# A change to a kernel

A Trainium2 kernel in raw Bass. Each change is traced through the code before it is run; then its result is given, and at the end why.

## The inputs

From the reference program:

~~~python
kernel_name = 'mk_vit_tower_postln_d2_tok_img512_r4_1fc5e0'
~~~

The reference program's inputs, by name, type and shape:

~~~text
x: float32 [32, 3, 96, 96]
L0_tok_W_main: float32 [64, 768]
L0_tok_b_main: float32 [64]
L0_tok_W_sx: float32 [16, 768]
L0_tok_b_sx: float32 [16]
L0_tok_W_sy: float32 [16, 768]
L0_tok_b_sy: float32 [16]
L0_tok_ln_g: float32 [128]
L0_tok_ln_b: float32 [128]
L0_attn_ke_w1: float32 [128, 128]
L0_attn_ke_b1: float32 [128]
L0_attn_ke_w2: float32 [128, 64]
L0_attn_ke_b2: float32 [64]
L0_attn_qe_w1: float32 [128, 128]
L0_attn_qe_b1: float32 [128]
L0_attn_qe_w2: float32 [128, 64]
L0_attn_qe_b2: float32 [64]
L0_attn_amp_w: float32 [128, 64]
L0_attn_amp_b: float32 [64]
L0_attn_v_w: float32 [128, 128]
L0_attn_v_b: float32 [128]
L0_attn_ln_g: float32 [128]
L0_attn_ln_b: float32 [128]
L0_attn_out_w: float32 [128, 128]
L0_attn_out_b: float32 [128]
L0_ffn_gamma: float32 [128]
L0_ffn_beta: float32 [128]
L0_ffn_Wd: float32 [64, 128, 128]
L0_ffn_spline_bases: float32 [64, 128, 16]
L0_ffn_spline_slopes: float32 [64, 128, 16]
L0_ffn_Wu: float32 [64, 128, 128]
L0_ffn_scale: float32 [64]
L1_attn_W_qkvb: float32 [1544, 128]
L1_attn_W_o: float32 [128, 512]
L1_attn_ln_g: float32 [128]
L1_attn_ln_b: float32 [128]
L1_ffn_gate_w: float32 [8, 128]
L1_ffn_w1: float32 [8, 512, 128]
L1_ffn_w2: float32 [8, 128, 512]
L1_ffn_w3: float32 [8, 512, 128]
L1_ffn_sw1: float32 [512, 128]
L1_ffn_sw2: float32 [128, 512]
~~~

## The kernel

This version passes the check below. Parts that the changes do not touch are left out, as marked.

~~~python
from contextlib import ExitStack
import concourse.bass as bass
from concourse import mybir
from concourse.alu_op_type import AluOpType as ALU
F32 = mybir.dt.float32
BF16 = mybir.dt.bfloat16
I32 = mybir.dt.int32
U8 = mybir.dt.uint8
ACT = mybir.ActivationFunctionType
X = mybir.AxisListType.X
D = 128
NIMG, NPATCH = 32, 36
TI = 11
PI = 3 * NPATCH
NI = TI * PI
NT = 9
N = NT * 128
IMG = 12 * 12
KF = 96
NBLK = (NIMG + 1) * IMG
CH = 396
EPS = 1e-5
PI32 = 3.1415927410125732
BELOW1 = 0.99999994
E0, E1 = 64, 8
GRID = 16
NH, HD = 8, 64
INNER = 512
# ... lines 29 to 31 left out
TILES9 = [(0, 4), (4, 8), (8, 9)]
# ... lines 33 to 35 left out
ROWS = ["tok_g", "tok_b", "v_b", "out_b", "l1_g", "l1_b"]
# ... lines 37 to 43 left out
CAT, NCONST = places()
def vit_kernel(nc, A, out, stop=99, dbg=None):
    with ExitStack() as ctx:
        def sb(name, shape, dt=F32):
            return ctx.enter_context(nc.sbuf_tensor(name, shape, dt))
        cst = sb("cst", [128, NCONST])
        C = {n: cst[:, a:b] for n, (a, b) in CAT.items()}
        rows = sb("rows", [128, len(ROWS) * 128])
        R = {n: rows[:, i * 128:(i + 1) * 128] for i, n in enumerate(ROWS)}
# ... lines 53 to 55 left out
        regA = sb("regA", [128, 2 * NBLK])
# ... lines 57 to 64 left out
        sw1, sw2 = regW[:, 3 * W1:3 * W1 + INNER], regW[:, 3 * W1 + INNER:3 * W1 + 2 * INNER]
        gate = sb("gate", [128, E1])
        tokw = sb("tokw", [KF, 8 * 256])
        attw = sb("attw", [128, 7 * 128])
        qkvw = sb("qkvw", [128, 3 * 512 + 8])
        wo = sb("wo", [128, 4 * 128])
        B = [sb(f"B{i}", [128, NI if i < 4 else N + 128]) for i in range(6)]
        HA = sb("HA", [128, TI, 128])
        HB = sb("HB", [128, TI, 128])
        stats = sb("stats", [128, TI, 6])
        mv = sb("mv", [128, TI, 2])
        rstd = sb("rstd", [128, TI])
        mhalf = sb("mhalf", [128, TI])
        zb = sb("zb", [128, 512], BF16)
# ... lines 79 to 92 left out
        pos = sb("pos", [128, NT])
        ohs = sb("ohs", [128, N], BF16)
# ... lines 95 to 101 stand in the diff
        B5u = regA[:, 8192:8192 + N + 128]
        picked = regA[:, 0:2 * N].rearrange("p (v n) -> p v n", v=2)
        def heads(t):
            return t[:, 0:NH * 128].rearrange("p (h f) -> p h f", h=NH)
        feat = regA[:, 0:4096].rearrange("p (v h f) -> p v h f", v=2, h=16)
        featT = regA[:, 4096:8192].rearrange("p (h v f) -> p h v f", h=NH, v=2)
        vals = regA[:, 8192:8704].rearrange("p (h e) -> p h e", h=NH)
        outs = regA[:, 8704:9216].rearrange("p (h e) -> p h e", h=NH)
        relus = regW[:, 13312:13312 + 16 * 130].rearrange("p (h f) -> p h f", h=16)
        xT = regW[:, 4096:4096 + N]
# ... lines 112 to 116 left out
        ww, n2t = heads(sb("ww", [128, NH * 128])), heads(sb("n2t", [128, NH * 128]))
# ... lines 118 to 122 left out
        hscs = sb("hscs", [128, 2, 6, NH])
        beta = sb("beta", [128, NT, NH])
        gs = regA[:, 0:4 * N]
# ... lines 126 to 131 stand in the diff
        S = {}
        def sems(*names):
            for n in names:
                S[n] = ctx.enter_context(nc.semaphore(n))
        sems("in_const", "in_tok", "in_blocks0", "in_blocks1", "in_blocks2", "in_wd", "in_wu", "in_att", "in_tab", "in_qkv", "in_ffn", "in_ffn2", "stored")
        sems("dve_step", "act_step", "pool_step", "consts_made", "pads_zero", "var_ready", "rstd_ready")
# ... lines 138 to 144 stand in the diff
             "n_ps", "n_done", "w_done", "n2_ps", "n2_done", "a_ps", "a_done", "n4_done", "x_ps", "x8_done", "e_ps", "m_ps", "m_done", "masks_done", "grams_copied", "e_done",
             "d_done", "t_ps", "o_ps", "o_done", "ot_ps", "ot_done", "y_ps", "y_done", "l1_step", "rv_done", "scales_done")
        sems("h3_ready", "h3T_ready", "gate_ps", "s1_ps", "s1_used", "sh_ps", "up_ps", "silu_done", "up_used", "g_done",
             "y1_ps", "y1_copied", "ov_up_ready", "ov_down_ready", "ffn_wd_used", "h3T_ps", "top_ready", "wtop_exp", "es_copied")
# ... lines 149 to 160 left out
        def post(ins, name):
            ins.then_inc(S[name], 1)
            count[name] = count.get(name, 0) + 1
        def done(eng, ins, name):
            post(ins, name)
            eng.wait_ge(S[name], count[name])
# ... lines 167 to 185 left out
        def _(sp):
            def load(dst, src, name):
                sp.dma_start(dst, src).then_inc(S[name], 16)
# ... lines 189 to 202 left out
            sp.wait_ge(S["tok_ps"], 3)
            load(tab[0:E0, :], A["tab"], "in_tab")
            load(tab[E0:128, :], A["tab"], "in_tab")
            if stop > 3:
                sp.wait_ge(S["win_ps"], 2 * (HG + LG))
                for dst, n in ((w1, "w1"), (sw1, "sw1"), (sw2, "sw2")):
                    load(dst, A[n], "in_ffn")
                sp.wait_ge(S["y_done"], NT - 1)
                sp.wait_ge(S["v_ps"], NT)
                sp.wait_ge(S["masks_done"], 4 * NT)
                load(w3, A["w3"], "in_ffn2")
                load(w2, A["w2"], "in_ffn2")
            if stop < 5:
                for n, v in (("in_wd", 16), ("in_wu", 16), ("in_att", 16), ("in_tab", 32), ("in_qkv", 48)):
                    sp.wait_ge(S[n], v)
            if stop == 1:
                sp.wait_ge(S["h0_ready"], 1)
                sp.dma_start(dbg[0:PI, :], HA[0:PI, :, :].rearrange("p a b -> p (a b)")).then_inc(S["stored"], 16)
            elif stop == 2:
# ... lines 222 to 234 stand in the diff
        def _(pe):
            I = C["ident"]
# ... lines 237 to 340 left out
            def route_and_sort(E, r, dup, src, meanwhile=lambda n: None):
# ... lines 342 to 359 left out
                for j in range(NT):
                    if j == 3:
# ... lines 362 to 364 left out
                        nc.tensor.matmul(ps[0:NOV, o:o + E], late.to_broadcast([E, NOV]), C["triI"][0:E, 0:E], start=True, stop=True)
                        nc.tensor.matmul(ps[0:NOV, o + 64:o + 64 + E], late.to_broadcast([E, NOV]), tri, start=True, stop=True)
                        nc.tensor.matmul(ps[0:NOV, o + 128:o + 128 + E], last_slot.to_broadcast([E, NOV]), I[0:E, 0:E],
# ... lines 368 to 370 left out
                    if j == 6:
                        pe.wait_ge(S["pair_cols"], r + 1)
                        for c in range(2):
# ... lines 374 to 380 stand in the diff
                                                B[1 + j % 2][:, g * 384:(g + 1) * 384], start=(j == 0), stop=(j == NT - 1))
                    post(last, "perm_used")
            def position_rows(o):
                for j in range(NT):
# ... lines 385 to 404 stand in the diff
                    a = g - HG if late_group else g // 2
                    first_window = g * GRP if late_group else up * E0 // 2 + a * GRP
                    at = window_starts(pe, first_window, GRP)
                    if a >= 2 or p > 0:
                        if up:
                            pe.wait_ge(S["upper_copied"], (p * HG + a - 1) * GRP)
                        else:
                            pe.wait_ge(S["win_copied"], (p * (HG + LG) + a - 1) * GRP)
                    if g == 2 * HG:
                        pe.wait_ge(S["ov0_ready"], p + 1)
# ... lines 415 to 428 left out
            pe.wait_ge(S["sorted_ready"], 1)
# ... lines 430 to 435 left out
            for g in range(GRID):
                for c in range(3):
                    if 4 <= n < 7:
                        pe.wait_ge(S["first_cells"], n - 3)
# ... lines 440 to 452 left out
            expert_windows(wu, ov_wu, 1)
# ... lines 454 to 462 stand in the diff
                for i in range(4):
# ... lines 464 to 467 left out
            def queries_keys(j):
# ... lines 469 to 472 left out
                mm(QK_BANK * 512 + 512, x, qkvw[:, 512:1024], 512).then_inc(S["qk_ps"], 1)
            def values(j):
                if j:
                    gram_bank_free(j - 1, 3)
                mm(V_BANK * 512, xT[:, j * 128:(j + 1) * 128], qkvw[:, 1024:1536], 512).then_inc(S["v_ps"], 1)
# ... lines 478 to 501 left out
            def turn_n(j, h):
                wait_tile(pe, j)("nt_done", 2 * h + 2)
                per_half(h, lambda hd, i: nc.tensor.transpose(ps[:, N_BANK[h] * 512 + i * 128:N_BANK[h] * 512 + (i + 1) * 128],
                                                              nt[j % 2][:, hd, :], I)).then_inc(S["n_ps"], 1)
            def square(j, h):
# ... lines 507 to 512 left out
                per_half(h, lambda hd, i: mm(b * 512 + i * 128, nt[j % 2][:, hd, :], nn[:, hd, :])).then_inc(S["n2_ps"], 1)
            def second_factor(j, h):
# ... lines 515 to 519 left out
                per_half(h, lambda hd, i: mm(b * 512 + i * 128, n2t[:, hd, :], n2[:, hd, :])).then_inc(S["a_ps"], 1)
            def third_factor(j, h):
# ... lines 522 to 524 left out
                per_half(h, lambda hd, i: mm(X_BANK[h] * 512 + i * 128, n2t[:, hd, :], ww[j % 2][:, hd, :])).then_inc(S["x_ps"], 1)
            def below(j, h):
# ... lines 527 to 529 left out
                per_half(h, lambda hd, i: mm(M_BANK[h] * 512 + i * 128, ct[j % 2][:, hd, :], nn[:, hd, :])).then_inc(S["m_ps"], 1)
            def solve_first(j, h):
# ... lines 532 to 534 left out
                per_half(h, lambda hd, i: mm(E_BANK[h] * 512 + i * 64, nn[:, hd, :], rhs_v[j % 2][:, hd, :], 64)).then_inc(S["e_ps"], 1)
            def substitute(j, h, r):
# ... lines 537 to 543 left out
                per_half(h, lambda hd, i: mm(T_BANK[2 * r + h] * 512 + i * 64, below_T[:, hd, :], known[:, hd, 0:64], 64)).then_inc(S["t_ps"], 1)
            def outputs(j, h):
# ... lines 546 to 548 left out
                per_half(h, lambda hd, i: mm(O_BANK[h] * 512 + i * 65, smm[j % 2][:, hd, :], delta[:, hd, :], 65)).then_inc(S["o_ps"], 1)
# ... lines 550 to 560 left out
                last.then_inc(S["y_ps"], 1)
            def both(piece, *args):
# ... lines 563 to 583 stand in the diff
                    gram(0, h // 2 - 1)
            gram(0, 3)
            queries_keys(1)
            for j in range(NT):
# ... lines 588 to 606 left out
                outputs_T(j)
# ... lines 608 to 620 stand in the diff
            shared = iter([(c, g) for c in range(4) for g in range(3)])
            def shared_up(count_):
                for _ in range(count_):
                    c, g = next(shared)
                    n = 3 * c + g
# ... lines 626 to 632 stand in the diff
            shared_up(3)
            pe.wait_ge(S["pairs_ready"], 2)
            position_rows(0)
            pe.wait_ge(S["in_ffn2"], 32)
            pe.wait_ge(S["sorted_ready"], 2)
            pe.wait_ge(S["posrow_ready"], 2)
            def up(k):
# ... lines 640 to 643 left out
                if k >= E1:
                    pe.wait_ge(S["ov_up_ready"], k - E1 + 1)
# ... lines 646 to 651 left out
            def down(k):
# ... lines 653 to 655 left out
                if k >= E1:
                    pe.wait_ge(S["ov_down_ready"], k - E1 + 1)
# ... lines 658 to 667 left out
            down(E1 + NOV - 1)
            pe.wait_ge(S["y1_copied"], E1 + NOV)
            columns_to_rows(1)
            for t in range(NT):
                for c in range(4):
                    last = nc.tensor.matmul(ps[:, t * 128:(t + 1) * 128], gs[:, c * N + t * 128:c * N + (t + 1) * 128],
# ... lines 674 to 680 stand in the diff
            for c in range(3):
                act.wait_ge(S["tok_ps"], c + 1)
# ... lines 683 to 720 left out
            nc.scalar.activation(tab_hi, tab, ACT.Copy).then_inc(S["tab_high"], 1)
            for g, (a, b) in enumerate(TILES4):
# ... lines 723 to 726 left out
                post(nc.scalar.activation(B[1][:, a * PI:b * PI], ps[:, o:o + (b - a) * PI], ACT.Identity,
                                          scale=Cc["ln_g"], bias=Cc["ln_b"]), "job_used")
# ... lines 729 to 744 left out
            for g, (a, b) in enumerate(TILES9):
                o = consume(J["z1T"] + g)
                post(nc.scalar.activation(sgT[:, a * 128:b * 128], ps[:, o:o + (b - a) * 128], ACT.Sign,
                                          scale=Cc["gamma"], bias=Cc["beta"]), "job_used")
            act.wait_ge(S["tab_rest"], 1)
            nc.scalar.activation(tab_hi[E0:128, :], tab[E0:128, :], ACT.Copy)
            nc.scalar.activation(tab_lo, tab[0:E0, :], ACT.Copy).then_inc(S["tab_low"], 1)
# ... lines 752 to 754 left out
            def copy_windows(p):
                for g in range(HG + LG):
                    if g == HG and p == 1:
                        posrow(0, 2048)
                    if g == HG:
                        act.wait_ge(S["merged"], p + 1)
                    at = window_starts(act, g * GRP if g < HG else E0 + (g - HG) * GRP, GRP)
                    act.wait_ge(S["win_ps"], p * (HG + LG) + g + 1)
                    for i in range(GRP):
                        o = (g % 2) * 512 + i * 128
                        ins = nc.scalar.activation(B[5][:, bass.ds(at[i], 128)], ps[:, o:o + 128], ACT.Copy)
# ... lines 766 to 774 stand in the diff
                                      scale=Cc["gamma"], bias=Cc["beta"]), "sorted_ready")
            copy_windows(0)
            done(act, nc.scalar.activation(B[5][:, 0:N], B[5][:, 0:N], ACT.Sigmoid), "hn_ready")
            post(nc.scalar.activation(B[2][:, 0:N], B[5][:, 0:N], ACT.Copy, scale=float(GRID)), "u_ready")
            for c in range(3):
                act.wait_ge(S["tab_ps"], c + 1)
                o = c * 1024
                post(nc.scalar.activation(picked[:, :, c * 384:(c + 1) * 384],
                                          ps[:, o:o + 1024].rearrange("p (v n) -> p v n", v=2)[:, :, 0:384], ACT.Copy), "first_cells")
            act.wait_ge(S["cell_ready"], 1)
            for g in range(1, GRID):
                if g >= 3:
                    act.wait_ge(S["tab_used"], 3 * (g - 2))
                post(nc.scalar.activation(masks[:, g % 2, :], B[1][:, 0:N], ACT.Relu, bias=C["from_cell"][:, g:g + 1]), "mask_ready")
# ... lines 789 to 794 stand in the diff
                w = wait_tile(act, j)
                w("qk_ps", 1)
# ... lines 797 to 800 left out
                nc.scalar.activation(relus[:, :, 0:2], qk[:, :, 62:64], ACT.Relu, scale=-1.0)
                nc.scalar.activation(relus[:, :, 66:130], qk, ACT.Relu, scale=-1.0).then_inc(S["relu_done"], 1)
            def values(j):
# ... lines 804 to 807 left out
                nc.scalar.activation(vals, ps[:, V_BANK * 512:(V_BANK + 1) * 512].rearrange("p (h e) -> p h e", h=NH),
                                     ACT.Copy).then_inc(S["vb_done"], 1)
            def features_T(j, h):
                wait_tile(act, j)("ft_ps", h + 1)
                o = FT_BANK[h] * 512
# ... lines 813 to 822 stand in the diff
                if q >= 2:
                    w("masks_done", q - 1)
# ... lines 825 to 832 stand in the diff
                    copy_grams(0, h // 2 - 1)
            copy_grams(0, 3)
            relu_parts(1)
            for j in range(NT):
# ... lines 837 to 853 left out
                for h in range(2):
                    w("e_ps", h + 1)
                    nc.scalar.activation(first[:, 4 * h:4 * h + 4, :], bank(E_BANK[h], 256).rearrange("p (h e) -> p h e", h=4),
                                         ACT.Copy).then_inc(S["e_done"], 1)
# ... lines 858 to 869 left out
                nc.scalar.activation(outT, bank(OT_BANK), ACT.Copy).then_inc(S["ot_done"], 1)
                if f + 1 < NT:
# ... lines 872 to 886 stand in the diff
            act.wait_ge(S["top_ready"], 1)
# ... lines 888 to 915 left out
        def _(pool):
            done(pool, nc.gpsimd.memset(mhalf[:], -0.5), "pool_step")
            nc.gpsimd.memset(zb[:], 0.0).then_inc(S["consts_made"], 1)
            nc.gpsimd.memset(oneb[:], 1.0).then_inc(S["consts_made"], 1)
            def inv_sqrt(n, p, t):
                pool.wait_ge(S["var_ready"], n)
                post(nc.gpsimd.tensor_tensor(rstd[0:p, 0:t], rstd[0:p, 0:t], mhalf[0:p, 0:t], ALU.pow), "rstd_ready")
# ... lines 923 to 927 left out
            nc.gpsimd.memset(B5u, 0.0).then_inc(S["upper_ready"], 1)
# ... lines 929 to 934 left out
            nc.gpsimd.tensor_tensor(tab, tab, tab_hi, ALU.subtract).then_inc(S["tab_rest"], 1)
            pool.wait_ge(S["tab_low"], 1)
            post(nc.gpsimd.tensor_tensor(tab_lo, tab[0:E0, :], tab_lo, ALU.subtract), "tab_split")
# ... lines 938 to 941 left out
            for w, dst in ((wd, ov_wd), (wu, ov_wu)):
# ... lines 943 to 949 stand in the diff
                wait_tile(pool, j)("nt_done", 2 * h + 2)
                nc.gpsimd.tensor_tensor(ww[j % 2][:, 4 * h:4 * h + 4, :], C["ident"].unsqueeze(1).to_broadcast([128, 4, 128]),
                                        nt[j % 2][:, 4 * h:4 * h + 4, :], ALU.subtract).then_inc(S["w_done"], 1)
            def gram_masks(j, q):
                wait_tile(pool, j)("grams_copied", q + 1)
                two = slice(2 * q, 2 * q + 2)
                nc.gpsimd.tensor_tensor(ct[j % 2][:, two, :], grams[:, q % 2, :, 0:128],
# ... lines 957 to 975 stand in the diff
                done(dve, ins, "dve_step")
            def norm(src, dst, p, t, n, stats_done=False):
                if not stats_done:
                    for i in range(t):
                        last = nc.vector.bn_stats(stats[0:p, i, :], src[0:p, i, :])
                    step(last)
                for i in range(t):
                    last = nc.vector.bn_aggr(mv[0:p, i, :], stats[0:p, i, :])
                step(last)
                post(nc.vector.tensor_scalar(rstd[0:p, 0:t], mv[0:p, 0:t, 1], EPS, None, ALU.add), "var_ready")
                dve.wait_ge(S["rstd_ready"], n)
                for i in range(t):
                    last = nc.vector.tensor_scalar(dst[0:p, i, :], src[0:p, i, :], mv[0:p, i, 0:1], rstd[0:p, i:i + 1],
                                                   ALU.subtract, ALU.mult)
                return last
            def over_tiles(row, p, t):
                return row[0:p, :].unsqueeze(1).to_broadcast([p, t, 128])
            def affine(buf, p, t, g, b, name):
                step(nc.vector.tensor_tensor(buf[0:p, 0:t, :], buf[0:p, 0:t, :], over_tiles(g, p, t), ALU.mult))
                done(dve, nc.vector.tensor_tensor(buf[0:p, 0:t, :], buf[0:p, 0:t, :], over_tiles(b, p, t), ALU.add), name)
            dve.wait_ge(S["in_const"], 64)
            nc.vector.tensor_copy(trib[:], C["triS"]).then_inc(S["consts_made"], 1)
            for c in range(3):
                dve.wait_ge(S["tok_own"], c + 1)
                own = B[1][:, c * CH:(c + 1) * CH]
# ... lines 1001 to 1075 left out
            done(dve, norm(HB, HA, 128, NT, 4), "z1_ready")
            dve.wait_ge(S["key_ps"], 1)
            step(nc.vector.tensor_tensor(key[:], ps[:, 0:NT * E0].rearrange("p (t e) -> p t e", e=E0),
                                         C["keybias"].unsqueeze(1).to_broadcast([128, NT, E0]), ALU.add))
            step(nc.vector.tensor_reduce(kmax[:], key[:], X, ALU.max))
            step(nc.vector.tensor_tensor(oh[:, :, 0, :], key[:], kmax[:].unsqueeze(2).to_broadcast([128, NT, E0]), ALU.is_equal))
            done(dve, nc.vector.tensor_copy(oh[:, :, 1, :], oh[:, :, 0, :]), "oh_ready")
            step(nc.vector.tensor_tensor(key[:], oh[:, :, 0, :], scale_row[:].unsqueeze(1).to_broadcast([128, NT, E0]), ALU.mult))
# ... lines 1084 to 1090 stand in the diff
            def route(E, r, dup, weight):
                M = dup * E
                dve.wait_ge(S["rank_ps"], r + 1)
                done(dve, nc.vector.tensor_copy(small[0:M, 0:1], ps[0:M, 1024:1025]), "cnt_ready")
                dve.wait_ge(S["start_ps"], r + 1)
                step(nc.vector.tensor_copy(small[0:M, 1:2], ps[0:M, 1536:1537]))
                step(nc.vector.tensor_tensor(small[0:M, 2:3], small[0:M, 1:2], small[0:M, 0:1], ALU.add))
# ... lines 1098 to 1120 left out
                step(nc.vector.tensor_scalar(small[0:NOV, 8:9], small[0:NOV, 12:13], 1.0, 0.0, ALU.subtract, ALU.max))
                done(dve, nc.vector.tensor_scalar(small[0:NOV, 9:10], small[0:NOV, 8:9], float(weight), None, ALU.mult), "pair_cols")
# ... lines 1123 to 1126 left out
                done(dve, nc.vector.tensor_copy(ovx[0:1, :], ps[0:1, 512:512 + NOV]), "pairs_ready")
                if r == 0:
# ... lines 1129 to 1141 stand in the diff
                    at = window_starts(dve, E0 // 2 + g * GRP, GRP)
                    dve.wait_ge(S["upper_ps"], p * HG + g + 1)
                    for i in range(GRP):
                        o = (2 + g % 2) * 512 + i * 128
                        done(dve, nc.vector.tensor_copy(B5u[:, bass.ds(at[i], 128)], ps[:, o:o + 128]), "upper_copied")
                dve.wait_ge(S["win_copied"], (p * (HG + LG) + HG) * GRP)
                post(nc.vector.copy_predicated(B[5][:, 0:N], upper[:], B5u[:, 0:N]), "merged")
            step(nc.vector.tensor_scalar(upper[:], C["slot"], srow[:, E0 // 2:E0 // 2 + 1], None, ALU.is_ge))
            dve.wait_ge(S["upper_ready"], 1)
# ... lines 1151 to 1155 left out
            dve.wait_ge(S["u_ready"], 1)
            step(nc.vector.tensor_tensor(fl, lp, u, ALU.is_gt))
            done(dve, nc.vector.tensor_tensor(fl, lp, fl, ALU.subtract), "cell_ready")
            step(nc.vector.scalar_tensor_tensor(lp, fl, float(GRID - 1), u, ALU.min, ALU.subtract))
            dve.wait_ge(S["first_cells"], 3)
            n = 0
            for g in range(1, GRID):
                m = masks[:, g % 2, :]
                dve.wait_ge(S["mask_ready"], g)
                for c in range(3):
# ... lines 1166 to 1169 left out
                    src = ps[:, o:o + 1024].rearrange("p (v n) -> p v n", v=2)[:, :, 0:384]
                    dst = picked[:, :, c * 384:(c + 1) * 384]
                    post(nc.vector.copy_predicated(dst, m[:, c * 384:(c + 1) * 384].unsqueeze(1).to_broadcast([128, 2, 384]), src), "tab_used")
                    n += 1
            dve.wait_ge(S["tab_used"], n)
# ... lines 1175 to 1187 stand in the diff
            def own(ins):
                own_steps[0] += 1
                ins.then_inc(S["l1_step"], 1)
                dve.wait_ge(S["l1_step"], own_steps[0])
# ... lines 1192 to 1200 left out
            def feature_sums(j, v):
                if v == 0:
                    wait_tile(dve, j)("prod_done", 1)
                return nc.vector.tensor_reduce(sums[:] if v == 0 else srow[:, 0:16], feat[:, v], X, ALU.add, apply_absolute_value=True)
            def head_scales(j):
                hsc = hscs[:, j % 2]
                own(nc.vector.tensor_tensor(sums[:], sums[:], srow[:, 0:16], ALU.add))
                sq, sk = sums[:, 0:8], sums[:, 8:16]
# ... lines 1209 to 1214 stand in the diff
            def gram(j, q):
                wait_tile(dve, j)("grams_copied", q + 1)
                g = bank(GRAM_BANK[q]).rearrange("p (h f) -> p h f", h=2)
                for i in range(2):
                    hd = 2 * q + i
                    last = nc.vector.scalar_tensor_tensor(nt[j % 2][:, hd, :], g[:, i, 0:128], hscs[:, j % 2, 2, hd:hd + 1],
                                                          C["maskN"], ALU.mult, ALU.mult)
                last.then_inc(S["nt_done"], 1)
# ... lines 1223 to 1228 stand in the diff
            head_scales(0)
            for q in range(4):
                gram(0, q)
            for j in range(NT):
# ... lines 1233 to 1248 left out
                for h in range(2):
                    w("m_ps", h + 1)
                    nc.vector.tensor_tensor(below_T[:, 4 * h:4 * h + 4, :], bank(M_BANK[h]).rearrange("p (h f) -> p h f", h=4),
                                            per_head(hsc[:, 2, :], h, 128), ALU.mult).then_inc(S["m_done"], 1)
# ... lines 1253 to 1256 left out
                for r in range(3):
                    for h in range(2):
# ... lines 1259 to 1261 left out
                        nc.vector.tensor_tensor(delta[:, 4 * h:4 * h + 4, 0:64], first[:, 4 * h:4 * h + 4, :],
                                                bank(T_BANK[2 * r + h], 256).rearrange("p (h e) -> p h e", h=4),
# ... lines 1264 to 1269 stand in the diff
                if f < NT:
                    gram(f, 3)
                for h in range(2):
                    w("o_ps", h + 1)
                    o = bank(O_BANK[h], 260).rearrange("p (h e) -> p h e", h=4)
                    hs_ = slice(4 * h, 4 * h + 4)
                    own(nc.vector.scalar_tensor_tensor(hsc[:, 4, hs_], o[:, :, 64], 8.0, hsc[:, 3, hs_], ALU.mult, ALU.add))
                    own(nc.vector.reciprocal(hsc[:, 5, hs_], hsc[:, 4, hs_]))
# ... lines 1278 to 1288 stand in the diff
            lg = key[:, :, 0:E1]
            step(nc.vector.tensor_copy(lg, ps[:, 1536:1536 + NT * E1].rearrange("p (t e) -> p t e", e=E1)))
            step(nc.vector.tensor_reduce(kmax[:], lg, X, ALU.max))
            done(dve, nc.vector.tensor_tensor(wtop[:], kmax[:], kmax[:], ALU.subtract), "top_ready")
            step(nc.vector.tensor_tensor(lg, lg, kmax[:].unsqueeze(2).to_broadcast([128, NT, E1]), ALU.is_equal))
            step(nc.vector.tensor_tensor(lg, lg, C["prefer"].unsqueeze(1).to_broadcast([128, NT, E1]), ALU.mult))
            step(nc.vector.tensor_reduce(kmax[:], lg, X, ALU.max))
            done(dve, nc.vector.tensor_tensor(oh[:, :, 0, 0:E1], lg, kmax[:].unsqueeze(2).to_broadcast([128, NT, E1]), ALU.is_equal), "oh_ready")
# ... lines 1297 to 1303 left out
            for k in range(E1 + NOV):
                if E1 <= k + 1 < E1 + NOV:
                    dve.wait_ge(S["up_ps"], k)
                    for v, w in enumerate((w1, w3)):
                        last = nc.vector.tensor_copy(ov1[:, (k + 1) % 2, v, :], w[:, bass.ds(places[k + 1 - E1], INNER)])
                    post(last, "ov_up_ready")
                dve.wait_ge(S["silu_done"], k + 1)
                if k >= 2:
# ... lines 1312 to 1326 stand in the diff
    o = {}
# ... lines 1328 to 1337 left out
    for hy in range(2):
        for hx in range(2):
            for k in range(2):
                own, far = tokw[:, n, 0], tokw[:, n, 1]
# ... lines 1342 to 1411 left out
~~~

## The check

Each version is built for the chip and then run in the instruction-level simulator with its race detector on. The run must end, and the outputs must be finite and agree with the reference within bounds. A version can fail by a data race, a semaphore race, a deadlock, NaN or inf, wrong values, a read of memory that it has not written, or a refusal by the build. The simulator fills memory that was never written with NaN and refuses most reads of bytes that still belong to an earlier tile.

## Change 1, to the kernel above

~~~diff
--- before.py
+++ after.py
@@ -95,7 +95,7 @@
         k64 = sb("k64", [128, 6, E0])
         offs = sb("offs", [128, E0 + NOV], I32)
         ovx = sb("ovx", [128, NOV], I32)
-        xm = sb("xm", [128, 4, 128])
+        hb = sb("hb", [128, 2, 128])
         scl = sb("scl", [128, NT])
         masks = sb("masks", [128, 2, N], U8)
         upper = sb("upper", [128, N], U8)
@@ -126,6 +126,9 @@
         sg = regA[:, 4608:5632].rearrange("p (u i) -> p u i", u=2)
         gg = regA[:, 5632:6656].rearrange("p (u i) -> p u i", u=2)
         ov1 = regW[:, 13312:16384].rearrange("p (u w i) -> p u w i", u=2, w=3)
+        h3T = regA[:, 6656:6656 + N]
+        yrows = B[4][:, 0:N].rearrange("p (t d) -> p t d", d=128)
+        unperm = [B[i][:, 0:N].rearrange("p (s t) -> p s t", s=NT) for i in (0, 1, 2, 5)]
         ps = ctx.enter_context(nc.psum_tensor("ps", [128, 4096], F32))
         def bank(b, n=512, p=128):
             return ps[0:p, b * 512:b * 512 + n]
@@ -138,7 +141,7 @@
         sems("tok_ps", "tok_own", "tok_used", "h0_ready", "job_ps", "job_used", "z0_ready", "phase_held", "kq_ready", "score_ready",
              "retr_ready", "h1_ready", "h1b_ready", "z1_ready", "dve_h1b", "tab_rest", "y_final", "sgT_ready", "sig_ready", "key_ps", "key_used")
         sems("oh_ready", "rank_ps", "cnt_ready", "start_ps", "route_cols", "rows_ps", "pair_cols", "late_ps", "slots_ready", "pairs_ps", "pairs_ready",
-             "perm_made", "perm_used", "sorted_ps", "sorted_ready", "win_ps", "upper_ps", "win_copied", "upper_copied", "upper_ready", "merged", "u_ready", "cell_ready", "first_cells", "cells_free", "ov0_ready", "yT_ps",
+             "perm_made", "perm_used", "unperm_made", "unsort_ps", "unsort_used", "tile_var", "tile_rstd", "hb_ready", "twice_ready", "sorted_ps", "sorted_ready", "win_ps", "upper_ps", "win_copied", "upper_copied", "upper_ready", "merged", "u_ready", "cell_ready", "first_cells", "cells_free", "ov0_ready", "yT_ps",
              "accs_copied", "hn_ready", "posrow_ready")
         sems("tab_split", "tab_high", "tab_low", "tab_ps", "tab_used", "mask_ready", "mask_used", "hs_ready", "h2_ready", "h2T_ready", "rows_used")
         sems("qk_ps", "v_ps", "relu_done", "vb_done", "prod_done", "ft_ps", "ft_done", "gram_ps", "nt_done", "gram_used", "beta_ps", "beta_done", "xT_ps", "xT_done",
@@ -222,13 +225,13 @@
                 sp.wait_ge(S["h1b_ready"], 3)
                 sp.dma_start(dbg[:, 0:N], HB[:, 0:NT, :].rearrange("p a b -> p (a b)")).then_inc(S["stored"], 16)
             elif stop == 3:
-                sp.wait_ge(S["h2_ready"], 1)
+                sp.wait_ge(S["h2_ready"], NT)
                 sp.dma_start(dbg[:, 0:N], HA[:, 0:NT, :].rearrange("p a b -> p (a b)")).then_inc(S["stored"], 16)
             elif stop == 4:
-                sp.wait_ge(S["h3_ready"], 1)
+                sp.wait_ge(S["h3_ready"], NT)
                 sp.dma_start(dbg[:, 0:N], HB[:, 0:NT, :].rearrange("p a b -> p (a b)")).then_inc(S["stored"], 16)
             else:
-                sp.wait_ge(S["y_final"], 1)
+                sp.wait_ge(S["y_final"], NT)
                 sp.dma_start(out, HA[:, 0:NT, :]).then_inc(S["stored"], 16)
             sp.wait_ge(S["stored"], 16)
         @block.tensor
@@ -374,7 +377,7 @@
                             last = nc.tensor.matmul(ps[0:1, 512 + c * 128:512 + c * 128 + NOV], small[0:NOV, 9 + c:10 + c],
                                                     I[0:NOV, 0:NOV], start=True, stop=True)
                         post(last, "pairs_ps")
-                    n = r * 18 + j
+                    n = r * NT + j
                     pe.wait_ge(S["perm_made"], n + 1)
                     for g in range(3):
                         last = nc.tensor.matmul(ps[:, 1536 + g * 512:1536 + g * 512 + 384], src[:, j, :],
@@ -385,20 +388,16 @@
                     last = nc.tensor.matmul(ps[:, o + j * 128:o + (j + 1) * 128], pos[:, j:j + 1].to_broadcast([128, 128]),
                                             I, start=True, stop=True)
                 post(last, "rows_ps")
-            def zero_acc():
-                for b, (s, e) in enumerate(TILES9):
-                    nc.tensor.matmul(bank(5 + b, (e - s) * 128), zb[:, 0:128], zb[:, 0:(e - s) * 128], start=True, stop=False,
-                                     skip_group_check=True)
-            def unsort(src, r):
-                zero_acc()
+            def unsort(r, i):
+                n = r * NT + i
+                if i >= 3:
+                    pe.wait_ge(S["unsort_used"], n - 2)
+                pe.wait_ge(S["unperm_made"], n + 1)
+                o = (5 + i % 3) * 512
                 for s_ in range(NT):
-                    n = r * 18 + 9 + s_
-                    pe.wait_ge(S["perm_made"], n + 1)
-                    for i in range(NT):
-                        last = nc.tensor.matmul(ps[:, 2560 + i * 128:2560 + (i + 1) * 128],
-                                                B[1 + n % 2][:, i * 128:(i + 1) * 128], src[:, s_, :],
-                                                start=False, stop=(s_ == NT - 1), skip_group_check=True)
-                    post(last, "perm_used")
+                    last = nc.tensor.matmul(ps[:, o:o + 128], unperm[i % 4][:, s_, :], yrows[:, s_, :],
+                                            start=(s_ == 0), stop=(s_ == NT - 1))
+                post(last, "unsort_ps")
             def expert_windows(w, late, p):
                 for g in range(2 * HG + LG):
                     late_group, up = g >= 2 * HG, g < 2 * HG and g % 2
@@ -454,9 +453,22 @@
             pe.wait_ge(S["win_copied"], 2 * (HG + LG) * GRP)
             columns_to_rows(0)
             pe.wait_ge(S["accs_copied"], 1)
-            unsort(HA, 0)
+            for i in range(7):
+                unsort(0, i)
             if stop == 3:
+                unsort(0, 7)
+                unsort(0, 8)
                 return
+            def tokens_T(g):
+                a, b = TILES9[g]
+                pe.wait_ge(S["h2_ready"], b)
+                for t in range(a, b):
+                    last = nc.tensor.transpose(ps[:, g * 512 + (t - a) * 128:g * 512 + (t - a + 1) * 128], HA[:, t, :], I)
+                post(last, "xT_ps")
+            tokens_T(0)
+            unsort(0, 7)
+            unsort(0, 8)
+            tokens_T(1)
             def mm(o, lhsT, rhs, n=128):
                 return nc.tensor.matmul(ps[:, o:o + n], lhsT, rhs, start=True, stop=True)
             def per_half(h, head):
@@ -563,21 +575,19 @@
                 for h in range(2):
                     piece(args[0], h, *args[1:])
             pe.wait_ge(S["in_qkv"], 48)
-            pe.wait_ge(S["h2_ready"], 1)
-            for t in range(NT):
-                last = nc.tensor.transpose(ps[:, t * 128:(t + 1) * 128], HA[:, t, :], I)
-            last.then_inc(S["xT_ps"], 1)
-            pe.wait_ge(S["xT_done"], 1)
-            for t in range(NT):
-                last = mm(1536 + t * NH, xT[:, t * 128:(t + 1) * 128], qkvw[:, 1536:1536 + NH], NH)
-            last.then_inc(S["beta_ps"], 1)
-            pe.wait_ge(S["beta_done"], 1)
             def run(f, *pieces):
                 if f < NT:
                     for piece, *i in pieces:
                         piece(f, *i)
+            pe.wait_ge(S["xT_done"], 1)
+            pe.wait_ge(S["unsort_used"], NT)
             queries_keys(0)
             values(0)
+            tokens_T(2)
+            pe.wait_ge(S["xT_done"], 3)
+            for t in range(NT):
+                last = mm(1536 + t * NH, xT[:, t * 128:(t + 1) * 128], qkvw[:, 1536:1536 + NH], NH)
+            post(last, "beta_ps")
             for h in range(NH):
                 features_T(0, h)
                 if h in (2, 4, 6):
@@ -608,13 +618,14 @@
                 project(j)
             if stop == 4:
                 return
-            pe.wait_ge(S["h3_ready"], 1)
+            for a, b in ((0, 8), (8, 9)):
+                pe.wait_ge(S["h3_ready"], b)
+                for t in range(a, b):
+                    last = nc.tensor.transpose(ps[:, 2560 + t * 128:2560 + (t + 1) * 128], HB[:, t, :], I)
+                post(last, "h3T_ps")
+            pe.wait_ge(S["h3T_ready"], 2)
             for t in range(NT):
-                last = nc.tensor.transpose(ps[:, t * 128:t * 128 + 128], HB[:, t, :], I)
-            post(last, "h3T_ps")
-            pe.wait_ge(S["h3T_ready"], 1)
-            for t in range(NT):
-                last = nc.tensor.matmul(ps[:, 1536 + t * E1:1536 + (t + 1) * E1], B[0][:, t * 128:(t + 1) * 128], gate[:],
+                last = nc.tensor.matmul(ps[:, 1536 + t * E1:1536 + (t + 1) * E1], h3T[:, t * 128:(t + 1) * 128], gate[:],
                                         start=True, stop=True)
             post(last, "gate_ps")
             pe.wait_ge(S["in_ffn"], 48)
@@ -626,7 +637,7 @@
                     if n >= 2:
                         pe.wait_ge(S["s1_used"], n - 1)
                     o = (6 + n % 2) * 512
-                    post(nc.tensor.matmul(ps[:, o:o + 384], sw1[:, c * 128:(c + 1) * 128], B[0][:, g * 384:(g + 1) * 384],
+                    post(nc.tensor.matmul(ps[:, o:o + 384], sw1[:, c * 128:(c + 1) * 128], h3T[:, g * 384:(g + 1) * 384],
                                           start=True, stop=True), "s1_ps")
             shared_up(3)
             route_and_sort(E1, 1, 1, HB, shared_up)
@@ -674,7 +685,8 @@
                                             sw2[:, c * 128:(c + 1) * 128], start=(c == 0), stop=(c == 3))
             post(last, "sh_ps")
             pe.wait_ge(S["accs_copied"], 2)
-            unsort(HA, 1)
+            for i in range(NT):
+                unsort(1, i)
         @block.scalar
         def _(act):
             act.wait_ge(S["in_const"], 64)
@@ -766,9 +778,8 @@
                         done(act, ins, "win_copied")
             def rows_out(r):
                 act.wait_ge(S["yT_ps"], r + 1)
-                post(nc.scalar.activation(HA[:, 0:NT, :], ps[:, 1536:1536 + N].rearrange("p (t d) -> p t d", d=128), ACT.Copy),
-                     "accs_copied")
-            act.wait_ge(S["perm_used"], 9)
+                post(nc.scalar.activation(B[4][:, 0:N], ps[:, 1536:1536 + N], ACT.Copy), "accs_copied")
+            act.wait_ge(S["perm_used"], NT)
             act.wait_ge(S["pairs_ready"], 1)
             post(nc.scalar.activation(B[4][:, 0:N].rearrange("p (g n) -> p g n", g=3),
                                       ps[:, 1536:3072].rearrange("p (g n) -> p g n", g=3)[:, :, 0:384], ACT.Identity,
@@ -789,6 +800,7 @@
             act.wait_ge(S["hs_ready"], 1)
             copy_windows(1)
             rows_out(0)
+            post(nc.scalar.activation(HB[:, 0:NT, :], HB[:, 0:NT, :], ACT.Copy, scale=2.0), "twice_ready")
             if stop == 3:
                 return
             def relu_parts(j):
@@ -813,10 +825,10 @@
                 nc.scalar.activation(featT[:, h, :, :], ps[:, o:o + 512].rearrange("p (v f) -> p v f", v=2), ACT.Copy).then_inc(S["ft_done"], 1)
             def evac(dst, bank_, h):
                 return nc.scalar.activation(dst[:, 4 * h:4 * h + 4, :], bank(bank_).rearrange("p (h f) -> p h f", h=4), ACT.Copy)
-            act.wait_ge(S["xT_ps"], 1)
-            nc.scalar.activation(xT, ps[:, 0:N], ACT.Copy).then_inc(S["xT_done"], 1)
-            act.wait_ge(S["beta_ps"], 1)
-            nc.scalar.activation(beta[:], bank(3, NT * NH).rearrange("p (t h) -> p t h", h=NH), ACT.Sigmoid).then_inc(S["beta_done"], 1)
+            def tokens_T(g):
+                a, b = TILES9[g]
+                act.wait_ge(S["xT_ps"], g + 1)
+                post(nc.scalar.activation(xT[:, a * 128:b * 128], ps[:, g * 512:g * 512 + (b - a) * 128], ACT.Copy), "xT_done")
             def copy_grams(j, q):
                 w = wait_tile(act, j)
                 w("gram_ps", q + 1)
@@ -825,8 +837,13 @@
                 elif j:
                     wait_tile(act, j - 1)("masks_done", q + 3)
                 nc.scalar.activation(grams[:, q % 2], bank(GRAM_BANK[q]).rearrange("p (h f) -> p h f", h=2), ACT.Copy).then_inc(S["grams_copied"], 1)
+            tokens_T(0)
+            tokens_T(1)
             relu_parts(0)
             values(0)
+            tokens_T(2)
+            act.wait_ge(S["beta_ps"], 1)
+            nc.scalar.activation(beta[:], bank(3, NT * NH).rearrange("p (t h) -> p t h", h=NH), ACT.Sigmoid).then_inc(S["beta_done"], 1)
             for h in range(NH):
                 features_T(0, h)
                 if h in (2, 4, 6):
@@ -872,15 +889,16 @@
                     relu_parts(f + 1)
             if stop == 4:
                 return
-            act.wait_ge(S["h3T_ps"], 1)
-            post(nc.scalar.activation(B[0][:, 0:N], ps[:, 0:N], ACT.Copy), "h3T_ready")
+            for n, (a, b) in enumerate(((0, 8), (8, 9))):
+                act.wait_ge(S["h3T_ps"], n + 1)
+                post(nc.scalar.activation(h3T[:, a * 128:b * 128], ps[:, 2560 + a * 128:2560 + b * 128], ACT.Copy), "h3T_ready")
             for c in range(4):
                 for g in range(3):
                     n = 3 * c + g
                     act.wait_ge(S["s1_ps"], n + 1)
                     o = (6 + n % 2) * 512
                     post(nc.scalar.activation(gs[:, c * N + g * 384:c * N + (g + 1) * 384], ps[:, o:o + 384], ACT.Gelu), "s1_used")
-            act.wait_ge(S["perm_used"], 27)
+            act.wait_ge(S["perm_used"], 2 * NT)
             post(nc.scalar.activation(B[4][:, 0:N].rearrange("p (g n) -> p g n", g=3),
                                       ps[:, 1536:3072].rearrange("p (g n) -> p g n", g=3)[:, :, 0:384], ACT.Copy), "sorted_ready")
             posrow(1, 0)
@@ -943,7 +961,13 @@
                 for i in range(NOV):
                     last = nc.gpsimd.tensor_copy(dst[:, i * 128:(i + 1) * 128], w[:, bass.ds(at[i], 128)])
                 post(last, "ov0_ready")
-            inv_sqrt(5, 128, NT)
+            def tile_inv_sqrt(n, i):
+                pool.wait_ge(S["tile_var"], n)
+                post(nc.gpsimd.tensor_tensor(rstd[:, i:i + 1], rstd[:, i:i + 1], mhalf[:, 0:1], ALU.pow), "tile_rstd")
+            def unsort(n0):
+                for i in range(NT):
+                    tile_inv_sqrt(n0 + i + 1, i)
+            unsort(0)
             if stop == 3:
                 return
             def one_minus_n(j, h):
@@ -957,19 +981,24 @@
                                         C["maskC"].unsqueeze(1).to_broadcast([128, 2, 128]), ALU.mult)
                 nc.gpsimd.tensor_tensor(smm[j % 2][:, two, :], grams[:, q % 2, :, 128:256],
                                         C["maskS"].unsqueeze(1).to_broadcast([128, 2, 128]), ALU.mult).then_inc(S["masks_done"], 1)
-            for j in range(NT):
+            for j in range(NT + 2):
                 if j >= 2:
+                    tile_inv_sqrt(NT + 2 * (j - 2) + 1, j - 2)
+                if 2 <= j < NT:
                     wait_tile(pool, j - 2)("o_ps", 2)
-                gram_masks(j, 0)
-                gram_masks(j, 1)
-                one_minus_n(j, 0)
-                gram_masks(j, 2)
-                one_minus_n(j, 1)
-                gram_masks(j, 3)
-            inv_sqrt(6, 128, NT)
-            inv_sqrt(7, 128, NT)
+                if j < NT:
+                    gram_masks(j, 0)
+                    gram_masks(j, 1)
+                    one_minus_n(j, 0)
+                if j >= 2:
+                    tile_inv_sqrt(NT + 2 * (j - 2) + 2, j - 2)
+                if j < NT:
+                    gram_masks(j, 2)
+                    one_minus_n(j, 1)
+                    gram_masks(j, 3)
+                    nc.gpsimd.tensor_tensor(hb[:, j % 2, :], HA[:, j, :], R["l1_b"], ALU.add).then_inc(S["hb_ready"], 1)
             if stop > 4:
-                inv_sqrt(8, 128, NT)
+                unsort(3 * NT)
         @block.vector
         def _(dve):
             def step(ins):
@@ -1084,7 +1113,7 @@
             step(nc.vector.tensor_reduce(scl[:], key[:], X, ALU.add))
             def perm_to(r, a, b):
                 for j in range(a, b):
-                    n = r * 18 + j
+                    n = r * NT + j
                     if n >= 2:
                         dve.wait_ge(S["perm_used"], n - 1)
                     post(nc.vector.tensor_scalar(B[1 + j % 2][:, 0:N], C["slot"], pos[:, j:j + 1], None, ALU.is_equal), "perm_made")
@@ -1129,13 +1158,34 @@
                     step(nc.vector.tensor_scalar(ohs[0:M, :], C["slot"][0:M, :], small[0:M, 1:2], None, ALU.is_ge))
                     done(dve, nc.vector.scalar_tensor_tensor(ohs[0:M, :], C["slot"][0:M, :], small[0:M, 2:3], ohs[0:M, :],
                                                              ALU.is_lt, ALU.mult), "slots_ready")
-            def perm_from(r):
-                dve.wait_ge(S["posrow_ready"], r + 1)
+            def make_unperm(r, i):
+                if i >= 4:
+                    dve.wait_ge(S["unsort_ps"], r * NT + i - 3)
+                if i == 3:
+                    dve.wait_ge(S["yT_ps"], r + 1)
                 for s_ in range(NT):
-                    n = r * 18 + 9 + s_
-                    dve.wait_ge(S["perm_used"], n - 1)
-                    post(nc.vector.tensor_scalar(B[1 + n % 2][:, 0:N], B[3][:, 0:N], C["slotcol"][:, s_:s_ + 1], None,
-                                                 ALU.is_equal), "perm_made")
+                    last = nc.vector.tensor_scalar(unperm[i % 4][:, s_, :], B[3][:, i * 128:(i + 1) * 128], C["slotcol"][:, s_:s_ + 1],
+                                                   None, ALU.is_equal)
+                post(last, "unperm_made")
+            def tile_stats(buf, i):
+                step(nc.vector.bn_stats(stats[:, i, :], buf[:, i, :]))
+                step(nc.vector.bn_aggr(mv[:, i, :], stats[:, i, :]))
+                post(nc.vector.tensor_scalar(rstd[:, i:i + 1], mv[:, i, 1:2], EPS, None, ALU.add), "tile_var")
+            def tile_norm(buf, i, n):
+                dve.wait_ge(S["tile_rstd"], n)
+                return nc.vector.tensor_scalar(buf[:, i, :], buf[:, i, :], mv[:, i, 0:1], rstd[:, i:i + 1], ALU.subtract, ALU.mult)
+            def unsort_and_norm(r, n0, name):
+                for i in range(NT):
+                    dve.wait_ge(S["unsort_ps"], r * NT + i + 1)
+                    o = (5 + i % 3) * 512
+                    done(dve, nc.vector.scalar_tensor_tensor(HA[:, i, :], ps[:, o:o + 128], scl[:, i:i + 1], HB[:, i, :],
+                                                             ALU.mult, ALU.add), "unsort_used")
+                    tile_stats(HA, i)
+                    if i:
+                        post(tile_norm(HA, i - 1, n0 + i), name)
+                    if i + 4 < NT:
+                        make_unperm(r, i + 4)
+                post(tile_norm(HA, NT - 1, n0 + NT), name)
             route(E0, 0, 2, 128)
             def copy_upper(p):
                 for g in range(HG):
@@ -1175,13 +1225,12 @@
             step(nc.vector.tensor_tensor(lp, lp, picked[:, 1, :], ALU.mult))
             done(dve, nc.vector.tensor_tensor(lp, picked[:, 0, :], lp, ALU.subtract), "hs_ready")
             copy_upper(1)
-            perm_from(0)
-            dve.wait_ge(S["perm_used"], 18)
-            for t in range(NT):
-                last = nc.vector.tensor_scalar(HA[:, t, :], ps[:, 2560 + t * 128:2560 + (t + 1) * 128], scl[:, t:t + 1], None, ALU.mult)
-            step(last)
-            step(nc.vector.scalar_tensor_tensor(HA[:, 0:NT, :], HB[:, 0:NT, :], 2.0, HA[:, 0:NT, :], ALU.mult, ALU.add))
-            done(dve, norm(HA, HA, 128, NT, 5), "h2_ready")
+            dve.wait_ge(S["posrow_ready"], 1)
+            for i in range(4):
+                make_unperm(0, i)
+            dve.wait_ge(S["twice_ready"], 1)
+            unsort_and_norm(0, 0, "h2_ready")
+            dve.wait_ge(S["h2_ready"], NT)
             if stop == 3:
                 return
             own_steps = [0]
@@ -1209,6 +1258,8 @@
                 own(nc.vector.reciprocal(hsc[:, 1, :], sk))
                 own(nc.vector.tensor_tensor(hsc[:, 2, :], hsc[:, 1, :], hsc[:, 1, :], ALU.mult))
                 nc.vector.tensor_scalar(hsc[:, 3, :], sq, 8.0 * EPS, None, ALU.mult)
+                if j == 0:
+                    dve.wait_ge(S["beta_done"], 1)
                 own(nc.vector.tensor_tensor(hsc[:, 2, :], hsc[:, 2, :], beta[:, j, :], ALU.mult))
                 wait_tile(dve, j)("vb_done", 1)
                 nc.vector.tensor_tensor(rhs_v[j % 2], vals, sk.unsqueeze(2).to_broadcast([128, NH, 64]), ALU.mult).then_inc(S["rv_done"], 1)
@@ -1223,6 +1274,12 @@
             def plus_w(j, dst, bank_, h):
                 return nc.vector.tensor_tensor(dst[:, 4 * h:4 * h + 4, :], bank(bank_).rearrange("p (h f) -> p h f", h=4),
                                                ww[j % 2][:, 4 * h:4 * h + 4, :], ALU.add)
+            def norm_affine(j):
+                own(tile_norm(HB, j, NT + 2 * j + 1))
+                own(nc.vector.tensor_tensor(HB[:, j, :], HB[:, j, :], R["l1_g"], ALU.mult))
+                dve.wait_ge(S["hb_ready"], j + 1)
+                own(nc.vector.tensor_tensor(HB[:, j, :], HB[:, j, :], hb[:, j % 2, :], ALU.add))
+                tile_stats(HB, j)
             products(0)
             feature_sums(0, 0)
             own(feature_sums(0, 1))
@@ -1264,6 +1321,10 @@
                                                 ALU.subtract).then_inc(S["d_done"], 1)
                     if f < NT and r < 2:
                         gram(f, r + 1)
+                    if j and r == 0:
+                        norm_affine(j - 1)
+                    if j and r == 1:
+                        post(tile_norm(HB, j - 1, NT + 2 * j), "h3_ready")
                 w("d_done", 6)
                 nc.vector.tensor_tensor(delta[:, :, 0:64], delta[:, :, 0:64], hsc[:, 2, :].unsqueeze(2).to_broadcast([128, NH, 64]),
                                         ALU.mult).then_inc(S["scales_done"], 1)
@@ -1278,11 +1339,10 @@
                     nc.vector.tensor_tensor(outs[:, hs_, :], o[:, :, 0:64], per_head(hsc[:, 5, :], h, 64), ALU.mult).then_inc(S["o_done"], 1)
                 w("y_ps", 1)
                 nc.vector.tensor_tensor(HB[:, j, :], bank(Y_BANK, 128), HA[:, j, :], ALU.add).then_inc(S["y_done"], 1)
-            dve.wait_ge(S["y_done"], NT)
-            step(norm(HB, HB, 128, NT, 6))
-            affine(HB, 128, NT, R["l1_g"], R["l1_b"], "dve_step")
-            step(nc.vector.tensor_tensor(HB[:, 0:NT, :], HB[:, 0:NT, :], HA[:, 0:NT, :], ALU.add))
-            done(dve, norm(HB, HB, 128, NT, 7), "h3_ready")
+                w("y_done", 1)
+                tile_stats(HB, j)
+            norm_affine(NT - 1)
+            done(dve, tile_norm(HB, NT - 1, 3 * NT), "h3_ready")
             if stop == 4:
                 return
             dve.wait_ge(S["gate_ps"], 1)
@@ -1312,15 +1372,12 @@
                     dve.wait_ge(S["y1_ps"], k - 1)
                 post(nc.vector.tensor_tensor(gg[:, k % 2, :], ps[:, (k % 2) * 1024 + 512:(k % 2) * 1024 + 1024], sg[:, k % 2, :],
                                              ALU.mult), "g_done")
-            perm_from(1)
-            dve.wait_ge(S["perm_used"], 36)
-            for t in range(NT):
-                last = nc.vector.tensor_scalar(HA[:, t, :], ps[:, 2560 + t * 128:2560 + (t + 1) * 128], scl[:, t:t + 1], None, ALU.mult)
-            step(last)
+            dve.wait_ge(S["posrow_ready"], 2)
+            for i in range(4):
+                make_unperm(1, i)
             dve.wait_ge(S["sh_ps"], 1)
-            step(nc.vector.tensor_tensor(HA[:, 0:NT, :], ps[:, 0:N].rearrange("p (t d) -> p t d", d=128), HA[:, 0:NT, :], ALU.add))
-            step(nc.vector.tensor_tensor(HA[:, 0:NT, :], HA[:, 0:NT, :], HB[:, 0:NT, :], ALU.add))
-            done(dve, norm(HA, HA, 128, NT, 8), "y_final")
+            step(nc.vector.tensor_tensor(HB[:, 0:NT, :], ps[:, 0:N].rearrange("p (t d) -> p t d", d=128), HB[:, 0:NT, :], ALU.add))
+            unsort_and_norm(1, 3 * NT, "y_final")
 def pack(a):
     import numpy as np
     f = np.float32
~~~

### Trace

1. Hunks in order.
- `xm` (512 columns) is replaced by `hb` (256); `h3T` is placed in regA 6656:7808, `yrows` in B[4], `unperm` in B[0], B[1], B[2], B[5]. New semaphores cover unperm/unsort, tile_var/tile_rstd, hb and twice.
- SP waits for NT on h2_ready, h3_ready and y_final.
- PE: perm count is `r * NT + j`; `unsort(r, i)` works per token tile in banks 5 to 7; `tokens_T(g)` uses banks 0 to 2; beta moves after values(0); the h3 transposes move to banks 5 to 7.
- ACT: rows_out goes to B[4]; HB is doubled; xT and h3T are copied in parts.
- Pool: per-tile inverse roots, plus `hb`.
- DVE: `make_unperm`, per-tile norms, and a new tail.

2. Space and columns. `hb` is smaller than `xm`. regA has gs 0:4608, sg to 5632, gg to 6656, h3T to 7808, and B5u from 8192, so these are disjoint. h3T overlaps featT (4096:8192). ACT wrote featT and its PE readers finished before h3T_ps, on which ACT waits. B[0] to B[2] hold NI = 11*108 = 1188 columns, and unperm needs 1152.

3. Can `make_unperm(0, 0)` overwrite a B[0] that PE still reads as the window source? DVE arrives after merged, while the late windows of p=1 may be running. `expert_windows(w, late, p)` takes no source argument, and windows 128 wide at runtime starts are what the N + 128 = 1280 columns of B[4] and B[5] suit; B[0] has 1188. B[5] is the output and B[4] the sorted input, so B[4] is the source. Its next overwrite, rows_out, waits for yT_ps. B[1] and B[2] held the cell and u rows, whose readers ended with mask_ready 15 and DVE's own steps. B[5] is guarded by `if i == 3: dve.wait_ge(S["yT_ps"], r + 1)`.

4. Unsort, round 0. i=0 has no unsort_used wait: bank 5 was read by rows_out, and accs_copied 1 comes first. i=3 waits for unsort_used 1, freeing bank 5. i=7 waits for 5, so tile 4 in bank 6 is free. make_unperm(0,4) waits for unsort_ps 1 before rewriting B[0]; i=8 waits for 5, so tile 4 has left it. lhsT is [slot, token] and rhs [slot, d], so the result is [token, d]; accumulation runs from s_=0 to 8 in one bank, with one group there.

5. Can this loop lock? DVE trip i waits for unsort_ps i+1 and posts h2_ready i. PE issues tiles 0 to 6, where tile 6 needs the unperm made in trip 2. `tokens_T(0)` needs h2_ready 4, posted in trip 4; tiles 7 and 8 follow; `tokens_T(1)` needs 8, posted in trip 8 after unsort 8. `tokens_T(2)` needs the ninth. Each need precedes its wait. Pool serves tile_var 1 to 9 one by one.

6. Values in round 0. ACT doubles HB and DVE waits for twice_ready before `scl * ps + HB`. This equals the removed expression with factor 2.0. HA no longer receives rows, so no reader of the old rows remains.

7. tile_rstd counts in attention. y of tile 0 gives tile_var 10, and Pool serves it at j=2. norm_affine(0), in DVE trip 1, waits for 10; its tile_stats posts 11, and the r=1 norm waits for 11. Is Pool stuck before 11? It needs o_ps of tile 0, masks (2,0) and (2,1), and nt_done 2 of tile 2. DVE runs gram(f,1) before norm_affine at r=0, and that call waited for grams_copied 2. ACT's third gram copy needs masks_done 1, which Pool supplies ahead of 11. Last tile: Pool j=10 waits for 26 and 27; norm_affine(8) waits for 26 and the final norm for 27. The tail starts at 28 on both sides. No cycle shows.

8. `hb[:, j % 2, :]` has two slots. Pool writes slot 0 for j=2 at the end of trip 2, after tile_var 11, which DVE posts after the completed add reading hb of tile 0. HA tile j is final by then through h2_ready, xT and the gram chain. The sum HB*g + (HA + b) is the old affine plus residual, regrouped.

9. Does a Vector instruction read an unfinished predecessor? The Trainium skill says pipeline drain does not make a same-engine read-after-write safe. bn_stats and bn_aggr go through `step`, the affine parts through `own`, and the pow result through tile_rstd. `w("y_done", 1)` precedes stats on HB. The per-tile table behind wait_tile is left out, so y_done's entry cannot be checked.

10. PSUM in the moved prologue. queries_keys(0) waits for xT_done 1 and unsort_used 9, not xT_done 2, so a QK or V bank equal to 1 would collide with ACT's copy of bank 1. Beta now writes bank 3 after values(0), and PE no longer waits for beta_done before features_T. QK_BANK, V_BANK and FT_BANK stand in left-out lines. The unsort_used wait fits QK banks among 5 to 7, but nothing printed settles it. DVE does wait for beta_done at j == 0 before reading beta.

11. h3 transposes. Tiles 0 to 7 fill banks 5 and 6 after h3_ready 8, tile 8 fills bank 7 after 9. ACT reads 5 and 6 while PE writes 7, so these do not meet. At h3_ready 8, DVE may still read Y_BANK for tile 8; earlier T and O reads precede project(8). Y_BANK is left out, so a clash needs it to be 5 or 6. gate_ps in bank 3 and s1 in 6 and 7 follow h3T_ready 2.

12. Final part. HB += shared output reads banks 0 to 2 after sh_ps, while PE goes on to banks 5 to 7 after accs_copied 2. PE's unsort(1,3) waits for unsort_used 10, tile (1,0). Unperm round 1 writes B[0] to B[2] after posrow_ready 2; perm readers ended at 18, which ACT awaits before sorted_ready. B[0] no longer carries h3T. y_final reaches 9 before SP reads HA.

13. perm counts: round 1 starts at n=9 in B[1] and waits for 8, n=11 waits for 10; ACT's 2*NT = 18 matches. Round 0's unsort reads of B[1] and B[2] ended at unsort_ps 9, awaited by DVE.

14. Weighing: no printed line yields a fault. The riskiest new access is the unperm write to B[0] to B[2] while late windows run, closed by the B[4]/B[5] widths and by the yT_ps wait for B[5]. The unseen bank numbers of steps 10 and 11 remain as residual risk, as a bank conflict. The forecast is a pass.

Verdict before the run: it passes the check (chance of passing: 73 in 100).

### Result

The version passed the check.

## Why change 1 passed

A near version deadlocked:

~~~text
DeadlockException: Deadlock detected!
simulate(): machine quiescent with 65 timeline(s) still parked — deadlock:
  core 0 I-3847: parked on SemWait { wait: SyncWait { sync_type: semaphore, id: 152, ant_name: Some("perm_made"), wait_mode: sem_ge_imm, wait_value: Some(19), wait_reg: None }, receive_overhead_ns: 29 }
  core 0 I-5775: parked on SemWait { wait: SyncWait { sync_type: semaphore, id: 233, ant_name: Some("s1_ps"), wait_mode: sem_ge_imm, wait_value: Some(10), wait_reg: None }, receive_overhead_ns: 8 }
[cut]
~~~

From that version to this one:

~~~diff
--- before.py
+++ after.py
@@ -378,5 +378,5 @@
                                                     I[0:NOV, 0:NOV], start=True, stop=True)
                         post(last, "pairs_ps")
-                    n = r * 18 + j
+                    n = r * NT + j
                     pe.wait_ge(S["perm_made"], n + 1)
                     for g in range(3):
@@ -780,5 +780,5 @@
                 act.wait_ge(S["yT_ps"], r + 1)
                 post(nc.scalar.activation(B[4][:, 0:N], ps[:, 1536:1536 + N], ACT.Copy), "accs_copied")
-            act.wait_ge(S["perm_used"], 9)
+            act.wait_ge(S["perm_used"], NT)
             act.wait_ge(S["pairs_ready"], 1)
             post(nc.scalar.activation(B[4][:, 0:N].rearrange("p (g n) -> p g n", g=3),
@@ -899,5 +899,5 @@
                     o = (6 + n % 2) * 512
                     post(nc.scalar.activation(gs[:, c * N + g * 384:c * N + (g + 1) * 384], ps[:, o:o + 384], ACT.Gelu), "s1_used")
-            act.wait_ge(S["perm_used"], 27)
+            act.wait_ge(S["perm_used"], 2 * NT)
             post(nc.scalar.activation(B[4][:, 0:N].rearrange("p (g n) -> p g n", g=3),
                                       ps[:, 1536:3072].rearrange("p (g n) -> p g n", g=3)[:, :, 0:384], ACT.Copy), "sorted_ready")
@@ -1114,5 +1114,5 @@
             def perm_to(r, a, b):
                 for j in range(a, b):
-                    n = r * 18 + j
+                    n = r * NT + j
                     if n >= 2:
                         dve.wait_ge(S["perm_used"], n - 1)
~~~

The change deletes DVE's `perm_from` and PE's old `unsort(src, r)`, which gave each round nine further `perm_made` and nine further `perm_used` counts respectively. Every number built on 18 per round therefore had to become NT = 9. Here PE and DVE both use `n = r * NT + j`, so round 1 starts at n = 9. DVE waits for perm_used 8, which round 0 supplies, and posts perm_made 10, the value PE waits for. ACT's `act.wait_ge(S["perm_used"], 2 * NT)` asks for 18, exactly the total of both rounds.

The near version kept `n = r * 18 + j`. At r = 1, j = 0 PE asked for 19, as the message prints for `perm_made`, while round 0 had made nine. DVE, which would post the next one, computes n = 18 and waits for perm_used 17, also against nine; that wait is not among the printed lines, so its part is likely from the code. The message also shows a wait for `s1_ps` 10, ACT's wait at n = 9 of the Gelu loop; PE, stopped in the sort, issues no more shared matmuls. ACT's old 27 would also have exceeded the 18 increments (not run alone).

The rule comes from the code and the message: a wait for a value above every increment that can still come parks for ever.

On a chip. No chip run of this version is shown, and a pass in the simulator leaves that open.

The trace in hindsight. Step 13 decided the point that the near version broke: n = 9 waits for 8, n = 11 for 10, and 2*NT = 18 matches the two rounds' total. Step 14 named a different risk, the unperm write, as the greatest. Steps 5 and 7, recounted, hold: tile_rstd runs to 9, then 10 to 27, and the tail starts at 28. Step 3 infers the window source from buffer widths, and steps 7, 9, 10 and 11 touch left-out lines, namely f, the wait_tile table and the bank constants. The pass settles the doubts of steps 10 and 11 for the simulator's run only.

To carry over. When a change removes a block that incremented a shared semaphore, recount the increments per round and check every wait value and index base built on the old count, on each engine that uses it.
